# A change to a kernel

A Trainium2 kernel in raw Bass. Each change is traced through the code before it is run; then its result is given, and at the end why.

## The inputs

From the reference program:

~~~python
kernel_name = 'mk_macaron_d1_jaxref_r8_08ded8'
~~~

The reference program's inputs, by name, type and shape:

~~~text
L0_attn_x: float32 [8, 512, 256]
L0_attn_w_q: float32 [256, 2048]
L0_attn_w_kv: float32 [256, 1024]
L0_attn_w_dense: float32 [2048, 256]
L0_ffn_sim_matrix: float32 [256, 16]
L0_ffn_gates: float32 [16]
L0_ffn_q_proj: float32 [16, 256, 128]
L0_ffn_k_proj: float32 [16, 256, 128]
L0_ffn_v_proj: float32 [16, 256, 128]
L0_ffn_o_proj: float32 [16, 128, 256]
~~~

## The kernel

This version passes the check below. Parts that the changes do not touch are left out, as marked.

~~~python
from contextlib import ExitStack
import concourse.bass as bass
from concourse import mybir
ALU = mybir.AluOpType
ACT = mybir.ActivationFunctionType
AX = mybir.AxisListType
F32 = mybir.dt.float32
F32R = mybir.dt.float32r
BF16 = mybir.dt.bfloat16
F16 = mybir.dt.float16
P = 128
B, SEQ, C = 8, 512, 256
CK = C // P
QT = SEQ // P
TILES = B * QT
E, H = 16, 128
HEADS, GROUPS, D = 16, 4, 128
PER = HEADS // GROUPS
LN_EPS = 1e-5
NORM_MIN = 1e-12
SCALE = float(H) ** -0.5
MASKED = -1e30
QKV = 3 * H
OG = E // 2
RING = 4
STAGE_MIX, MIX_IN_FLIGHT = 10, 4
STAGE_OUT, OUT_IN_FLIGHT = 4, 2
AHEAD = 3
ON_POOL = (5, 9, 13)
class Resident:
    pass
def reach(eng, sem, value):
    if not isinstance(value, int) or value > 0:
        eng.wait_ge(sem, value)
def settle(eng):
    eng.nop(nofuse=True)
def tile_of(x, T):
    if isinstance(T, int):
        return x[:, T, :]
    return x[:, bass.ds(T, 1), :].rearrange("p a c -> p (a c)")
def as_f32(ap):
    return ap.bitcast(F32)
class Constants:
    def __init__(self, nc, ctx, m):
        def sb(n, shape):
            return ctx.enter_context(nc.sbuf_tensor(n, shape, F32))
        def sem(n):
            return ctx.enter_context(nc.semaphore(n))
        self.m = m
        self.sim = sb("sim", [P, CK, E])
        self.sq = sb("sim_sq", [P, CK, E])
        self.norm = sb("sim_norm", [P, E])
        self.rnorm = sb("sim_rnorm", [P, E])
        self.simn = sb("sim_unit", [P, CK, E])
        self.gate = sb("gate_rows", [P, E])
        self.loaded, self.filled, self.squared = sem("const_loaded"), sem("const_filled"), sem("sim_squared")
        self.summed, self.copied, self.clamped = sem("sim_summed"), sem("sim_copied"), sem("sim_clamped")
        self.powered, self.unit = sem("sim_powered"), sem("sim_unit_ready")
        self.hi, self.lo = sem("sim_hi_ready"), sem("sim_lo_ready")
        self.gexp, self.gsum = sem("gate_exp_ready"), sem("gate_sum_ready")
    def load(self, sp, sim_matrix, gates):
        sp.dma_start(self.sim[:], sim_matrix.rearrange("(k p) e -> p k e", p=P)).then_inc(self.loaded, 16)
        sp.dma_start(self.gate[:], gates.partition_broadcast(P)).then_inc(self.loaded, 16)
    def fill(self, pool, ones):
        m, filled = self.m, self.filled
# ... lines 66 to 75 left out
        pool.affine_select(out=m.mask[:], in_=m.mask[:], compare_op=ALU.is_ge, fill=MASKED, base=0,
                           pattern=[[-1, P]], channel_multiplier=1).then_inc(filled, 1)
        pool.tensor_scalar(m.rank[:], m.rank_i[:], 1.0 / 64, None, ALU.mult).then_inc(filled, 1)
        pool.wait_ge(filled, 10)
    def inverse_norm(self, pool):
# ... lines 81 to 90 left out
    def squares(self, dve):
        dve.wait_ge(self.loaded, 32)
        dve.tensor_tensor(self.sq[:], self.sim[:], self.sim[:], ALU.mult).then_inc(self.squared, 1)
# ... lines 94 to 98 left out
    def copy_sums(self, dve, sums):
        dve.wait_ge(self.summed, 1)
        dve.tensor_copy(self.norm[:], sums).then_inc(self.copied, 1)
    def units(self, dve):
# ... lines 103 to 105 left out
        last.then_inc(self.unit, 1)
    def split_lo(self, dve):
        dve.wait_ge(self.unit, 1)
        dve.wait_ge(self.hi, CK)
        for k in range(CK):
            last = dve.tensor_tensor(self.m.simw[:, k, E:2 * E], self.simn[:, k], as_f32(self.m.simw[:, k, 0:E]),
                                     ALU.subtract)
        last.then_inc(self.lo, 1)
    def gate_exps(self, act):
        act.wait_ge(self.loaded, 32)
        act.activation(self.gate[:], self.gate[:], ACT.Exp, scale=-1.0).then_inc(self.gexp, 1)
    def split_hi(self, act):
        act.wait_ge(self.unit, 1)
        for k in range(CK):
            act.activation(self.m.simw[:, k, 0:E], self.simn[:, k], ACT.Copy).then_inc(self.hi, 1)
def ffn_slots(eng, slot):
    for T in range(TILES + 2):
        slot(T, T % QT)
def inside(T, lag):
    return not isinstance(T, int) or 0 <= T - lag < TILES
def mix_bank(T, e):
    return (e if not inside(T, 2) else e + e // 2) % RING
def out_bank(T, g):
    return (g if not inside(T, 0) else 3 * g + 2) % RING
def lo_of(n):
    if n in ON_POOL:
        return "pool", ON_POOL.index(n) + 1
    return "dve", n + 1 - sum(i < n for i in ON_POOL)
def ffn(nc, m, name, const, sim_matrix, gates, q_proj, k_proj, v_proj, o_proj, x_in, out):
    with ExitStack() as ctx:
        def sb(n, shape, dt=F32):
            return ctx.enter_context(nc.sbuf_tensor(f"{name}_{n}", shape, dt))
        def ps(n):
            return ctx.enter_context(nc.psum_tensor(f"{name}_{n}", [P, 512], F32))
        def sem(n):
            return ctx.enter_context(nc.semaphore(f"{name}_{n}"))
        wm = sb("mix_weights", [P, E, 2, CK, QKV], F32R)
        wo = sb("out_weights", [P, OG, 2, 2 * C], F32R)
        stage_mix = nc.alloc_sbuf_tensor_at(f"{name}_mix_stage", [P, STAGE_MIX, CK * QKV], F32,
                                            offset=nc.sbuf_base - 4 * OG * 2 * 2 * C)
        stage_out = sb("out_stage", [P, STAGE_OUT, 2 * C])
# ... lines 147 to 149 left out
        rstd = sb("ln_rstd", [P, 2])
# ... lines 151 to 180 left out
        kT = sb("kT", [P, QT, 2, P], F32R)
# ... lines 182 to 193 left out
        tr = ps("transposes")
        sc = ps("scores")
        pt = ps("probs_av")
        if const:
            x_first, x_rest = [sem(f"x_first{i}") for i in range(3)], sem("x_rest")
        mix_loaded, out_loaded = m.mix_loaded, m.out_loaded
        w_hi, w_lo, w_lo_pool = m.w_hi, m.w_lo, m.w_lo_pool
# ... lines 201 to 207 left out
        mix_ready, mix_done, out_ready, out_done = sem("mix_rdy"), sem("mix_done"), sem("out_rdy"), sem("out_done")
# ... lines 209 to 216 left out
            stored = sem("stored")
        block = ctx.enter_context(nc.Block())
        def staged(eng, n):
            if n < E:
                rounds = nth * E // MIX_IN_FLIGHT + n // MIX_IN_FLIGHT + 1
                eng.wait_ge(mix_loaded[n % MIX_IN_FLIGHT], 48 * rounds)
            else:
                rounds = nth * OG // OUT_IN_FLIGHT + (n - E) // OUT_IN_FLIGHT + 1
                eng.wait_ge(out_loaded[(n - E) % OUT_IN_FLIGHT], 16 * rounds)
        def hi_done(eng, n):
            eng.wait_ge(w_hi, nth * (E + OG) + n + 1)
        def split_done(eng, n):
            where, count = lo_of(n)
            if where == "pool":
                eng.wait_ge(w_lo_pool, nth * len(ON_POOL) + count)
            else:
                eng.wait_ge(w_lo, nth * (E + OG - len(ON_POOL)) + count)
        def weight_halves(n):
            if n < E:
                return (stage_mix[:, n % STAGE_MIX, :], wm[:, n, 0].rearrange("p k n -> p (k n)"),
                        wm[:, n, 1].rearrange("p k n -> p (k n)"))
            return stage_out[:, (n - E) % STAGE_OUT, :], wo[:, n - E, 0], wo[:, n - E, 1]
# ... lines 239 to 246 left out
        def _(sp):
            def load_x(sp, sem, t0, t1):
                sp.dma_start(m.x[:, t0:t1, :], x_rows[:, t0:t1, :]).then_inc(sem, 16)
            def load_mix(e):
                if e >= STAGE_MIX:
                    split_done(sp, e - STAGE_MIX)
                if e >= MIX_IN_FLIGHT:
                    hi_done(sp, e - MIX_IN_FLIGHT)
                dst = stage_mix[:, e % STAGE_MIX].rearrange("p (k n) -> p k n", k=CK)
                for i, proj in enumerate((q_proj, k_proj, v_proj)):
                    sp.dma_start(dst[:, :, i * H:(i + 1) * H],
                                 proj[e].rearrange("(k p) h -> p k h", p=P)).then_inc(mix_loaded[e % MIX_IN_FLIGHT], 16)
            def load_out(g):
                if g >= STAGE_OUT:
                    split_done(sp, E + g - STAGE_OUT)
                if g >= OUT_IN_FLIGHT:
                    hi_done(sp, E + g - OUT_IN_FLIGHT)
                dst = stage_out[:, g % STAGE_OUT].rearrange("p (e c) -> p e c", e=2)
                sp.dma_start(dst, o_proj[2 * g:2 * g + 2].rearrange("e h c -> h e c")).then_inc(
                    out_loaded[g % OUT_IN_FLIGHT], 16)
            if const:
                x_rows = x_in.rearrange("b (t p) c -> p (b t) c", p=P)
                load_x(sp, x_first[0], 0, 1)
                const.load(sp, sim_matrix, gates)
            load_mix(0)
            if const:
                load_x(sp, x_first[1], 1, 2)
            load_mix(1)
            load_mix(2)
            if const:
                load_x(sp, x_first[2], 2, QT)
            for e in range(3, E):
                load_mix(e)
            for g in range(STAGE_OUT):
                load_out(g)
            if const:
                for b in range(1, B):
                    load_x(sp, x_rest, b * QT, (b + 1) * QT)
            for g in range(STAGE_OUT, OG):
                load_out(g)
            if out is not None:
                out_rows = out.rearrange("b (t p) c -> b p t c", p=P)
                with sp.Fori(0, B) as b:
                    sp.wait_ge(x_merged, b * QT + QT)
                    sp.dma_start(out_rows[bass.ds(b, 1)].rearrange("a p t c -> p (a t) c"),
                                 m.x[:, bass.ds(b * QT, QT), :]).then_inc(stored, 16)
                sp.wait_ge(stored, 16 * B)
        @block.tensor
        def _(pe):
            def bank_free(T, i):
# ... lines 297 to 299 left out
                elif not inside(T, 0) and (T > TILES or p >= 0):
                    pe.wait_ge(out_done, OG * (T - 2) + p + 1)
                elif p < 0:
                    if p == -1 and not inside(T, 0):
                        pe.wait_ge(out_done, OG * (T - 2))
                    else:
                        pe.wait_ge(mix_done, E * T + (-1, -1, 0, 1)[p])
                elif p % 3 == 2:
                    pe.wait_ge(out_done, OG * (T - 2) + p // 3 + 1)
                else:
                    pe.wait_ge(mix_done, E * T + p - p // 3 + 1)
# ... lines 311 to 318 left out
            def gate_dots(T, t):
                pe.wait_ge(yT_hi, T + 1)
                pe.wait_ge(yT_lo, T + 1)
                if const and isinstance(T, int) and T == 0:
                    pe.wait_ge(const.lo, 1)
                reach(pe, dot_read, T)
                for k in range(CK):
# ... lines 326 to 409 left out
        def _(dve):
            def ln_stats(T, t):
                if const and isinstance(T, int) and T < QT:
                    dve.wait_ge(x_first[min(T, 2)], 16)
                elif const:
                    dve.wait_ge(x_rest, 16 * (B - 1))
                dve.bn_stats(stats[:, t % 2], tile_of(m.x, T)).then_inc(stats_done, 1)
# ... lines 417 to 427 left out
            def split_y(T, t):
                dve.wait_ge(yT_hi, T + 1)
                dve.tensor_tensor(yT[:, t % 2, 1], tr[:, 0:C], as_f32(yT[:, t % 2, 0]), ALU.subtract).then_inc(yT_lo, 1)
# ... lines 431 to 441 left out
            def gate_top(T, t):
                dve.wait_ge(logit_done, 3 * T + 2)
                settle(dve)
                dve.max(top[:], logit[:]).then_inc(top_done, 1)
            def gate_key_top(T, t):
                dve.wait_ge(pool_gate, 9 * T + 6)
                settle(dve)
                dve.max(key_top[:], key[:]).then_inc(key_top_done, 1)
            def gate_kept(T, t):
                dve.wait_ge(pool_gate, 9 * T + 9)
                dve.wait_ge(g_exp_done, T + 1)
                dve.tensor_tensor(g_kept[:], g_exp[:], chosen[:], ALU.mult).then_inc(kept_done, 1)
            def gate_sum(T, t):
                dve.wait_ge(kept_done, T + 1)
                dve.tensor_reduce(g_sum[:], g_kept[:], AX.X, ALU.add).then_inc(logit_done, 1)
            def gate_rsum(T, t):
                dve.wait_ge(logit_done, 3 * T + 3)
                dve.reciprocal(g_rsum[:], g_sum[:]).then_inc(rsum_done, 1)
            def gate_weights(T, t):
                dve.wait_ge(rsum_done, T + 1)
                dve.tensor_scalar(w[:, t], g_kept[:], g_rsum[:, 0:1], None, ALU.mult).then_inc(w_done, 1)
# ... lines 463 to 501 left out
            def split_probs(T, t):
                n = (t + 1) * P
                dve.wait_ge(pt_hi, T + 1)
                dve.tensor_tensor(pT[:, 0:t + 1, 1], pt[:, 0:n].rearrange("p (j q) -> p j q", q=P),
                                  as_f32(pT[:, 0:t + 1, 0]), ALU.subtract).then_inc(pt_lo, 1)
            def prob_rsum(T, t):
                dve.wait_ge(exp_done, T + 1)
                dve.reciprocal(p_rsum[:], p_sum[:]).then_inc(p_rsum_done, 1)
            def output_weights(T, t):
                dve.wait_ge(p_rsum_done, T + 1)
                dve.tensor_scalar(w_out[:, t % 2], w[:, t], p_rsum[:, 0:1], 0.5, ALU.mult, ALU.mult).then_inc(w_out_done, 1)
            def sum_av(T, t):
                dve.wait_ge(av_ready, T + 1)
                dve.tensor_copy(av_half[:], pt[:, P:2 * P]).then_inc(av_half_done, 1)
                reach(dve, av_lo, T)
                dve.wait_ge(av_half_done, T + 1)
                dve.tensor_tensor(av[:], pt[:, 0:P], av_half[:], ALU.add).then_inc(av_done, 1)
# ... lines 519 to 570 left out
                            output_weights(T - 1, prev)
                        if e == 13:
                            sum_av(T - 1, prev)
            if const:
                const.squares(dve)
            ln_stats(0, 0)
            ln_aggregate(0, 0)
# ... lines 578 to 602 left out
        def _(act):
            def y_squares(T, t):
                act.wait_ge(y_done, T + 1)
                reach(act, ss_min_done, T - 1)
                reach(act, ss_done, T)
                act.activation(y_sq[:], y[:, t % 2], ACT.Square, accum_out=y_ss[:, t % 2:t % 2 + 1]).then_inc(ss_done, 1)
            def split_y(T, t):
                act.wait_ge(yT_tr, T + 1)
                act.activation(yT[:, t % 2, 0], tr[:, 0:C], ACT.Copy).then_inc(yT_hi, 1)
            def split_qk(T, t):
                act.wait_ge(qk_tr, T + 1)
                act.activation(qT[:, 0], tr[:, 0:P], ACT.Copy)
                act.activation(kT[:, t, 0], tr[:, P:2 * P], ACT.Copy).then_inc(qk_hi, 1)
# ... lines 616 to 619 left out
            def exponentials(T, t):
                n = (t + 1) * P
                act.wait_ge(scores_ready, T + 1)
                act.wait_ge(sbias_done, T + 1)
                reach(act, p_rsum_done, T)
                act.activation(prob[:, 0:n], sc[:, 0:n], ACT.Exp, bias=s_bias[:, 0:1], scale=SCALE,
                               accum_out=p_sum[:, 0:1]).then_inc(exp_done, 1)
            def split_probs(T, t):
                n = (t + 1) * P
                act.wait_ge(pt_tr, T + 1)
                act.activation(pT[:, 0:t + 1, 0], pt[:, 0:n].rearrange("p (j q) -> p j q", q=P), ACT.Copy).then_inc(pt_hi, 1)
            def split_weights(n):
                raw, hi, lo = weight_halves(n)
                staged(act, n)
                if n == E:
                    split_done(act, E - 1)
                    split_done(act, ON_POOL[-1])
                act.activation(hi, raw, ACT.Copy).then_inc(w_hi, 1)
            def slot(T, t):
                for e in range(E):
# ... lines 640 to 650 left out
                        exponentials(T - 1, (t + 3) % QT)
                    if e == 9 and inside(T, 1):
                        split_probs(T - 1, (t + 3) % QT)
            if const:
                const.gate_exps(act)
            y_squares(0, 0)
            split_y(0, 0)
# ... lines 658 to 666 left out
        def _(pool):
            def ln_rstd(T, t):
                pool.wait_ge(mv_done, T + 1)
                reach(pool, rstd_done, T)
                settle(pool)
                pool.tensor_scalar(var_eps[:], mv[:, t % 2, 1:2], LN_EPS, None, ALU.add).then_inc(var_done, 1)
                pool.wait_ge(var_done, T + 1)
                reach(pool, y_done, T - 1)
                pool.tensor_tensor(rstd[:, t % 2:t % 2 + 1], var_eps[:], m.power[:, 0:1], ALU.pow).then_inc(rstd_done, 1)
            def y_rnorm(T, t):
                pool.wait_ge(ss_done, T + 1)
                reach(pool, rn_done, T)
                settle(pool)
                pool.tensor_scalar(y_ss_min[:], y_ss[:, t % 2:t % 2 + 1], NORM_MIN ** 2, None, ALU.max).then_inc(ss_min_done, 1)
                pool.wait_ge(ss_min_done, T + 1)
                reach(pool, logit_done, 3 * (T - 2) + 2)
                pool.tensor_tensor(y_rn[:, t % 2:t % 2 + 1], y_ss_min[:], m.power[:, 0:1], ALU.pow).then_inc(rn_done, 1)
            def gate_choice(T, t):
# ... lines 685 to 688 left out
                settle(pool)
                pool.tensor_scalar(idle[:], top[:, 0:1], 0.0, None, ALU.is_le).then_inc(pool_gate, 1)
                pool.tensor_scalar(neg_max[:], top[:, 0:1], 0.0, -1.0, ALU.max, ALU.mult).then_inc(pool_gate, 1)
                pool.tensor_scalar(gated[:], logit[:], 0.0, None, ALU.max).then_inc(pool_gate, 1)
# ... lines 693 to 699 left out
            def gate_chosen(T, t):
                n = 9 * T
                pool.wait_ge(key_top_done, T + 1)
                pool.wait_ge(pool_gate, n + 7)
                settle(pool)
                pool.tensor_scalar(fallback[:], key[:], key_top[:, 1:2], idle[:, 0:1], ALU.is_ge, ALU.mult).then_inc(pool_gate, 1)
                pool.wait_ge(pool_gate, n + 8)
                pool.tensor_tensor(chosen[:], fallback[:], active[:], ALU.add).then_inc(pool_gate, 1)
# ... lines 708 to 766 left out
            gate_chosen(0, 0)
            y_rnorm(1, 1)
            ffn_slots(pool, slot)
HL = 2
K_COLS = GROUPS * D
PT_STEP = 3 * P
PT_COLS = 13 * P
LAST_LAG = 3
PROB_SCALE = 2.0 ** 15
PROB_AT = (0, P, 3 * P, 6 * P)
PROB_COLS = 10 * P
def load_attention_weights(nc, wq, wk, wv, wd, w_q, w_kv, w_dense):
    cols = 1024
    kv = w_kv.rearrange("(k p) n -> p k n", p=P)
    q = w_q.rearrange("(k p) n -> p k n", p=P)
    dense = w_dense.rearrange("(h p) c -> p h c", p=P)
    per = cols // C
    pieces = [(kv[:, k, 0:K_COLS], wk, k, 0, K_COLS) for k in range(CK)]
    pieces += [(kv[:, k, K_COLS:], wv, k, 0, K_COLS) for k in range(CK)]
    pieces += [(q[:, k, n:n + cols], wq, k, n, cols) for n in range(0, HEADS * D, cols) for k in range(CK)]
    pieces += [(dense[:, h:h + per, :], wd, 0, h * C, cols) for h in range(0, HEADS, per)]
    slots = 8
    with ExitStack() as ctx:
        stage = ctx.enter_context(nc.sbuf_tensor("attn_weight_stage", [P, slots, cols], F32))
        loaded = [ctx.enter_context(nc.semaphore(f"aw_loaded{i}")) for i in range(slots)]
        hi = ctx.enter_context(nc.semaphore("aw_hi"))
        lo = ctx.enter_context(nc.semaphore("aw_lo"))
        block = ctx.enter_context(nc.Block())
        @block.sync
        def _(sp):
            for n, (src, _, _, _, width) in enumerate(pieces):
                reach(sp, lo, n - slots + 1)
                dst = stage[:, n % slots, 0:width]
                if len(src.shape) == 3:
                    dst = dst.rearrange("p (h c) -> p h c", c=C)
                sp.dma_start(dst, src).then_inc(loaded[n % slots], 16)
        @block.scalar
        def _(act):
            for n, (_, dst, k, at, width) in enumerate(pieces):
                act.wait_ge(loaded[n % slots], 16 * (n // slots + 1))
                act.activation(dst[:, 0, k, at:at + width], stage[:, n % slots, 0:width], ACT.Copy).then_inc(hi, 1)
        @block.vector
        def _(dve):
            for n, (_, dst, k, at, width) in enumerate(pieces):
                dve.wait_ge(hi, n + 1)
                dve.tensor_tensor(dst[:, 1, k, at:at + width], stage[:, n % slots, 0:width],
                                  as_f32(dst[:, 0, k, at:at + width]), ALU.subtract).then_inc(lo, 1)
def projections(h):
    if h == 14:
        return {"B": ("q", 15), "C": ("z", 0), "D": ("z", 1), "E": ("z", 2), "F": ("z", 3)}
    if h == 15:
        return {"C": ("q", 0), "E": ("k", 0)}
    extra = {0: {"C": ("v", 0, 0), "D": ("v", 0, 1), "E": ("v", 0, 2)}, 1: {"C": ("v", 0, 3)}, 2: {"E": ("k", 1)},
             3: {"E": ("v", 1, 0)}, 4: {"E": ("v", 1, 1)}, 5: {"E": ("v", 1, 2)}, 6: {"E": ("v", 1, 3)},
             7: {"E": ("k", 2)}, 11: {"E": ("k", 3)}}
    return {"B": ("q", h + 1)} | extra.get(h, {})
PROLOGUE = [("z", 0), ("z", 1), ("z", 2), ("z", 3), ("q", 0), ("k", 0)]
NEXT_ITEM = [("z", 0), ("z", 1), ("z", 2), ("z", 3), ("q", 0), ("k", 0)]
USES = [(h, place, what) for h in range(HEADS) for place, what in sorted(projections(h).items())]
ITEM_USES = len(USES)
def use_index(b, h, place):
    n = [i for i, (uh, up, _) in enumerate(USES) if (uh, up) == (h, place)][0]
    return len(PROLOGUE) + ITEM_USES * b + n
# ... lines 830 to 834 left out
def attention_slots(slot):
    def run(eng):
        for b in range(B):
            for h in range(HEADS):
                slot(b, h)
        for h in range(LAST_LAG):
            slot(B, h)
    return run
def turn_of(i):
    return QT - 1 - i
# ... lines 845 to 847 left out
    if isinstance(b, int) and not 0 <= number < B * HEADS:
        return None
    return item, head, number
def attention(nc, m, w_q, w_kv, w_dense, out):
    with ExitStack() as ctx:
        def sb(n, shape, dt=F32):
            return ctx.enter_context(nc.sbuf_tensor(f"attn_{n}", shape, dt))
        def ps(n):
            return ctx.enter_context(nc.psum_tensor(f"attn_{n}", [P, 512], F32))
        def sem(n):
            return ctx.enter_context(nc.semaphore(f"attn_{n}"))
        wq = sb("wq", [P, HL, CK, HEADS * D], F32R)
        wk = sb("wk", [P, HL, CK, K_COLS], F32R)
        wv = sb("wv", [P, HL, CK, K_COLS], F32R)
        wd = sb("wd", [P, HL, 1, HEADS * C], F32R)
        load_attention_weights(nc, wq, wk, wv, wd, w_q, w_kv, w_dense)
        stats = sb("ln_stats", [P, QT, 6])
        mv = sb("ln_mean_var", [P, QT, 2])
        var_eps = sb("ln_var_eps", [P, QT])
        rstd = sb("ln_rstd", [P, QT])
        z = sb("z", [P, QT, C])
        zT = sb("zT", [P, HL, CK, SEQ], F32R)
        kT = sb("kT", [P, GROUPS, HL, SEQ], F32R)
        v = sb("v", [P, QT, HL, K_COLS], F32R)
        qT = sb("qT", [P, 2, HL, SEQ], F32R)
        s_bias = sb("score_neg_max", [P, 2, QT])
# ... lines 874 to 876 left out
        p_factor = sb("prob_factor", [P, 2, QT])
        prob = sb("probs", [P, HL * PROB_COLS], F16)
        turned = sb("turned", [P, 2, HL * PROB_COLS], F16)
        pT = sb("probsT", [P, HL, PT_COLS], F32R)
        cT = sb("ctxT", [P, 2, HL, SEQ], F32R)
        pj = [ps(f"projections{i}") for i in range(2)]
        sc = [ps(f"scores{i}") for i in range(QT - 1)]
        cx = ps("ctx")
# ... lines 885 to 890 left out
        t_landed, t_cast = [sem(f"turned{i}") for i in range(QT // 2)], sem("probsT")
        c_ready, c_hi, c_lo = sem("c_ready"), sem("c_hi"), sem("c_lo")
        d_ready, x_added = sem("d_ready"), sem("x_added")
        if out is not None:
            stored = sem("stored")
        block = ctx.enter_context(nc.Block())
        def use_halves(n, what):
            bank = pj[n % 2]
            if what[0] == "z":
                t = what[1]
                return (bank[:, 0:C].rearrange("p (k n) -> p k n", k=CK), zT[:, 0, :, t * P:(t + 1) * P],
                        zT[:, 1, :, t * P:(t + 1) * P])
            if what[0] == "q":
                return bank[:], qT[:, what[1] % 2, 0], qT[:, what[1] % 2, 1]
            if what[0] == "k":
                return bank[:], kT[:, what[1], 0], kT[:, what[1], 1]
            pair, j = what[1:]
            at = slice(pair * 2 * D, (pair + 1) * 2 * D)
            return bank[:, 0:2 * D], v[:, j, 0, at], v[:, j, 1, at]
        def prob_halves(i):
            at = HL * PROB_AT[i]
            return prob[:, at:at + HL * (i + 1) * P]
        def prob_half(half, i):
            return prob_halves(i).rearrange("p (j h k) -> p j h k", h=HL, k=P)[:, :, half]
        def landed(n, i):
            at = HL * PROB_AT[i]
            return turned[:, n % 2, at:at + HL * (i + 1) * P]
        def pair_of(i):
            return i // 2
        def pair_columns(buffer, pair):
            at, to = HL * PROB_AT[2 * pair], HL * (PROB_AT[2 * pair + 1] + (2 * pair + 2) * P)
            return buffer[:, at:to]
        def cast(i):
            blocks = pT[:].rearrange("p h (b q) -> p b h q", q=P)
            return blocks[:, i:i + 3 * i + 1:3]
        def scores_bank(i):
            return sc[turn_of(i) % (QT - 1)]
        def done_of(n, i):
            return QT * n + turn_of(i) + 1
        def has_projection(b, h, what):
            return not (isinstance(b, int) and (b == B or (b == B - 1 and h >= 14 and what in NEXT_ITEM)))
        @block.sync
        def _(sp):
            for n in range(B * HEADS):
                for pair in (1, 0):
                    sp.wait_ge(p_lo, done_of(n, 2 * pair))
                    reach(sp, t_cast, done_of(n - 2, 2 * pair))
                    sp.dma_start_transpose(pair_columns(turned[:, n % 2], pair).rearrange("p (j q) -> p j q", q=P),
                                           pair_columns(prob, pair)).then_inc(t_landed[pair], 16)
            if out is not None:
                out_rows = out.rearrange("b (t p) c -> b p t c", p=P)
                with sp.Fori(0, B) as b:
                    sp.wait_ge(x_added, b * 2 + 2)
                    sp.dma_start(out_rows[bass.ds(b, 1)].rearrange("a p t c -> p (a t) c"),
                                 m.x[:, bass.ds(b * QT, QT), :]).then_inc(stored, 16)
                sp.wait_ge(stored, 16 * B)
        @block.tensor
        def _(pe):
            def product(out_ap, stationary, moving, first, last):
                for n, (a, c) in enumerate(((0, 0), (1, 0), (0, 1))):
                    mm = pe.matmul(out_ap, stationary(a), moving(c), start=first and n == 0, stop=last and n == 2,
                                   skip_group_check=True)
                return mm
# ... lines 954 to 983 left out
            def attend(u):
# ... lines 985 to 990 left out
                if n == 0:
                    pe.wait_ge(zeroed, HL)
                reach(pe, c_lo, n)
                g = h // PER
# ... lines 995 to 1000 left out
            def dense(u, half):
                b, h, n = u
                if half == 0:
                    pe.wait_ge(c_lo, n + 1)
                if h == 0:
                    reach(pe, x_added, 2 * b - 1 + half)
                for t in (2 * half, 2 * half + 1):
                    mm = product(dn[half][:, (t % 2) * C:(t % 2 + 1) * C], lambda a: cT[:, h % 2, a, t * P:(t + 1) * P],
# ... lines 1009 to 1011 left out
            def slot(b, h):
                now, last = unit(b, h, 0), unit(b, h, LAST_LAG)
                def place(p):
                    what = projections(h).get(p)
                    if what and has_projection(b, h, what):
                        project(b + 1 if h >= 14 and what in NEXT_ITEM else b, use_index(b, h, p), what)
# ... lines 1018 to 1038 left out
        def _(dve):
            def layer_norm(b, t):
                T = b * QT + t
# ... lines 1042 to 1046 left out
            def layer_norm_apply(b, t):
                T = b * QT + t
                dve.wait_ge(rstd_done, T + 1)
                if not (isinstance(b, int) and b == 0):
                    dve.wait_ge(pj_ready, use_of(b - 1, ("z", t)) + 1)
                dve.tensor_scalar(z[:, t], tile_of(m.x, T), mv[:, t, 0:1], rstd[:, t:t + 1],
                                  ALU.subtract, ALU.mult).then_inc(z_done, 1)
            def split(n, what):
                raw, hi, lo = use_halves(n, what)
                dve.wait_ge(pj_hi, n + 1)
                if what[0] == "q":
                    dve.scalar_tensor_tensor(lo, raw, SCALE, as_f32(hi), ALU.mult, ALU.subtract).then_inc(pj_lo, 1)
                else:
                    dve.tensor_tensor(lo, raw, as_f32(hi), ALU.subtract).then_inc(pj_lo, 1)
# ... lines 1061 to 1073 left out
            def split_probs(u, i):
                _, h, n = u
                dve.wait_ge(p_hi, done_of(n, i))
                at, width = PROB_AT[i], (i + 1) * P
                dve.scalar_tensor_tensor(prob_half(1, i), expo[:, at:at + width].rearrange("p (j k) -> p j k", k=P),
                                         p_factor[:, h % 2, i:i + 1], prob_half(0, i),
                                         ALU.mult, ALU.subtract).then_inc(p_lo, 1)
# ... lines 1081 to 1085 left out
            def add_to_x(b):
                for half in range(2):
                    dve.wait_ge(d_ready, 2 * b + half + 1)
                    x = m.x[:, bass.ds(b * QT + 2 * half, 2), :].rearrange("p t c -> p (t c)") if not isinstance(b, int) \
                        else m.x[:, b * QT + 2 * half:b * QT + 2 * half + 2, :].rearrange("p t c -> p (t c)")
                    dve.tensor_tensor(x, x, dn[half][:], ALU.add).then_inc(x_added, 1)
            def slot(b, h):
                now, prev, last = unit(b, h, 0), unit(b, h, 1), unit(b, h, LAST_LAG)
                def place(p):
                    what = projections(h).get(p)
                    if what and has_projection(b, h, what):
                        split(use_index(b, h, p), what)
# ... lines 1098 to 1118 left out
                    if 9 <= h < 13:
                        layer_norm_apply(b + 1, h - 9)
                place("F")
                if h == LAST_LAG - 1 and last:
                    add_to_x(b - 1)
            for t in range(QT):
                layer_norm(0, t)
# ... lines 1126 to 1131 left out
        def _(act):
            def split(n, what):
                raw, hi, _ = use_halves(n, what)
                act.wait_ge(pj_ready, n + 1)
                act.activation(hi, raw, ACT.Copy, scale=SCALE if what[0] == "q" else 1.0).then_inc(pj_hi, 1)
            def exponential(u, i):
                _, h, n = u
                act.wait_ge(s_max, done_of(n, i))
                reach(act, p_lo, done_of(n - 1, i))
                at, width = PROB_AT[i], (i + 1) * P
                act.activation(expo[:, at:at + width], scores_bank(i)[:, 0:width], ACT.Exp, bias=s_bias[:, h % 2, i:i + 1],
                               accum_out=p_sum[:, h % 2, i:i + 1]).then_inc(e_done, 1)
            def split_probs(u, i):
                _, h, n = u
                act.wait_ge(r_done, 4 * n + 4 - i // 2 * 2)
                reach(act, t_landed[pair_of(i)], 16 * n)
                at, width = PROB_AT[i], (i + 1) * P
                act.activation(prob_half(0, i), expo[:, at:at + width].rearrange("p (j k) -> p j k", k=P), ACT.Copy,
                               scale=p_factor[:, h % 2, i:i + 1]).then_inc(p_hi, 1)
            def split_context(u):
                _, h, n = u
                act.wait_ge(c_ready, n + 1)
                act.activation(cT[:, h % 2, 0], cx[:], ACT.Copy, scale=1.0 / PROB_SCALE).then_inc(c_hi, 1)
            def slot(b, h):
                now, prev, last = unit(b, h, 0), unit(b, h, 1), unit(b, h, LAST_LAG)
                def place(p):
                    what = projections(h).get(p)
                    if what and has_projection(b, h, what):
                        split(use_index(b, h, p), what)
                if prev:
                    for i in reversed(range(QT)):
                        split_probs(prev, i)
                if last:
                    split_context(last)
                if now:
                    exponential(now, 3)
                    exponential(now, 2)
                place("B")
                if now:
                    exponential(now, 1)
                place("C")
                if now:
                    exponential(now, 0)
                place("D")
                place("E")
                place("F")
            for n, what in enumerate(PROLOGUE):
                split(n, what)
            attention_slots(slot)(act)
        @block.gpsimd
        def _(pool):
            def ln_rstd(b, t):
                T = b * QT + t
                pool.wait_ge(mv_done, T + 1)
                reach(pool, rstd_done, T - QT + 1)
                settle(pool)
                pool.tensor_scalar(var_eps[:, t:t + 1], mv[:, t, 1:2], LN_EPS, None, ALU.add).then_inc(var_done, 1)
                pool.wait_ge(var_done, T + 1)
                reach(pool, z_done, T - QT + 1)
                pool.tensor_tensor(rstd[:, t:t + 1], var_eps[:, t:t + 1], m.power[:, 0:1], ALU.pow).then_inc(rstd_done, 1)
            def cast_turned(u, i):
                b, h, n = u
                pool.wait_ge(t_landed[pair_of(i)], 16 * (n + 1))
                reach(pool, c_ready, n)
                pool.tensor_copy(cast(i), landed(n, i).rearrange("p (j h q) -> p j h q", h=HL, q=P)).then_inc(t_cast, 1)
            def slot(b, h):
                u = unit(b, h, 2)
                if u:
                    if u[2] + 1 < B * HEADS:
                        pool.wait_ge(p_lo, done_of(u[2] + 1, 0))
                    for i in reversed(range(QT)):
                        cast_turned(u, i)
                if 8 <= h < 12 and not (isinstance(b, int) and b >= B - 1):
                    ln_rstd(b + 1, h - 8)
            for half in range(HL):
                at = 3 * PT_STEP + 2 * P
                pool.memset(as_f32(pT[:, half, at:at + P]), 0.0).then_inc(zeroed, 1)
            for t in range(QT):
                ln_rstd(0, t)
            attention_slots(slot)(pool)
def program(nc, inputs, out, parts=("ffn1", "attn", "ffn2")):
    x_in, w_q, w_kv, w_dense, sim_matrix, gates, q_proj, k_proj, v_proj, o_proj = inputs
    with ExitStack() as ctx:
        def sb(n, shape, dt=F32):
            return ctx.enter_context(nc.sbuf_tensor(n, shape, dt))
        m = Resident()
        m.x = sb("x", [P, TILES, C])
        m.ident = sb("ident", [P, P])
        m.ident_bf = sb("ident_bf", [P, P], BF16)
        m.mask = sb("causal_mask", [P, P], BF16)
        m.power = sb("power", [P, E])
        m.rank_i = sb("rank_i", [P, E], mybir.dt.int32)
        m.rank = sb("rank", [P, E])
        m.sig = sb("sigmoid_gates", [P, E])
        m.simw = sb("sim_weights", [P, CK, 2 * E], F32R)
        m.mix_loaded = [ctx.enter_context(nc.semaphore(f"mix_loaded{i}")) for i in range(MIX_IN_FLIGHT)]
        m.out_loaded = [ctx.enter_context(nc.semaphore(f"out_loaded{i}")) for i in range(OUT_IN_FLIGHT)]
        m.w_hi, m.w_lo, m.w_lo_pool = [ctx.enter_context(nc.semaphore(n)) for n in ("w_hi", "w_lo", "w_lo_pool")]
        const = Constants(nc, ctx, m)
        ffn(nc, m, "ffn1", const, sim_matrix, gates, q_proj, k_proj, v_proj, o_proj, x_in, None if len(parts) > 1 else out)
        if "attn" in parts:
            attention(nc, m, w_q, w_kv, w_dense, None if "ffn2" in parts else out)
        if "ffn2" in parts:
            ffn(nc, m, "ffn2", None, None, None, q_proj, k_proj, v_proj, o_proj, None, out)
_INS = ["L0_attn_x", "L0_attn_w_q", "L0_attn_w_kv", "L0_attn_w_dense", "L0_ffn_sim_matrix", "L0_ffn_gates",
        "L0_ffn_q_proj", "L0_ffn_k_proj", "L0_ffn_v_proj", "L0_ffn_o_proj"]
def kernel(**inputs):
    import numpy as _np
    import concourse.bacc as _bacc
    from concourse import mybir as _mybir
    from concourse.bass_utils import run_bass_kernel_spmd as _run
    nc = _bacc.Bacc("TRN2", target_bir_lowering=False, num_devices=1)
    arrays, args = {}, []
    for name in _INS:
        a = _np.ascontiguousarray(inputs[name])
        arrays[f"in_{name}_dram"] = a
        args.append(nc.dram_tensor(f"in_{name}_dram", a.shape, _mybir.dt.from_np(a.dtype), kind="ExternalInput").ap())
    out = nc.dram_tensor("out_0_dram", (B, SEQ, C), F32, kind="ExternalOutput").ap()
    program(nc, args, out)
    r = _run(nc, [arrays], core_ids=[0])
    return r.results[0]["out_0_dram"]
~~~

## The check

Each version is built for the chip and then run in the instruction-level simulator with its race detector on. The run must end, and the outputs must be finite and agree with the reference within bounds. A version can fail by a data race, a semaphore race, a deadlock, NaN or inf, wrong values, a read of memory that it has not written, or a refusal by the build. The simulator fills memory that was never written with NaN and refuses most reads of bytes that still belong to an earlier tile.

## Change 1, to the kernel above

~~~diff
--- before.py
+++ after.py
@@ -1,3 +1,4 @@
+import math
 from contextlib import ExitStack
 import concourse.bass as bass
 from concourse import mybir
@@ -26,6 +27,7 @@
 STAGE_MIX, MIX_IN_FLIGHT = 10, 4
 STAGE_OUT, OUT_IN_FLIGHT = 4, 2
 AHEAD = 3
+EARLY_LO = (5, 6, 8, 9, 12, 13, 14, 15)
 ON_POOL = (5, 9, 13)
 class Resident:
     pass
@@ -40,6 +42,57 @@
     return x[:, bass.ds(T, 1), :].rearrange("p a c -> p (a c)")
 def as_f32(ap):
     return ap.bitcast(F32)
+HL = 2
+K_COLS = GROUPS * D
+Q_COLS = 1024
+EARLY = 8
+LATE = 4
+class AttentionWeights:
+    def __init__(self, nc, ctx, w_q, w_kv, w_dense):
+        kv = w_kv.rearrange("(k p) n -> p k n", p=P)
+        q = w_q.rearrange("(k p) n -> p k n", p=P)
+        dense = w_dense.rearrange("(h p) c -> p h c", p=P)
+        per = Q_COLS // C
+        self.pieces = [(kv[:, k, 0:K_COLS], "wk", k, 0, K_COLS) for k in range(CK)]
+        self.pieces += [(kv[:, k, K_COLS:], "wv", k, 0, K_COLS) for k in range(CK)]
+        self.pieces += [(q[:, k, n:n + Q_COLS], "wq", k, n, Q_COLS) for n in range(0, HEADS * D, Q_COLS) for k in range(CK)]
+        self.pieces += [(dense[:, h:h + per, :], "wd", 0, h * C, Q_COLS) for h in range(0, HEADS, per)]
+        self.loaded = [ctx.enter_context(nc.semaphore(f"aw_loaded{i}")) for i in range(EARLY)]
+        self.hi = ctx.enter_context(nc.semaphore("aw_hi"))
+        self.lo = ctx.enter_context(nc.semaphore("aw_lo"))
+    def shapes(self):
+        return {"kT": [P, GROUPS, HL, SEQ], "wk": [P, HL, CK, K_COLS], "wv": [P, HL, CK, K_COLS],
+                "wq": [P, HL, CK, HEADS * D]}
+    def words(self):
+        return sum(math.prod(shape[1:]) for shape in self.shapes().values())
+    def place(self, nc, at, small):
+        self.small = small
+        self.big = nc.alloc_sbuf_tensor_at("early_stage", [P, LATE, Q_COLS], F32, offset=at)
+        self.early, self.end = {}, {}
+        for name, shape in self.shapes().items():
+            size = 4 * math.prod(shape[1:])
+            if name != "kT":
+                self.early[name] = nc.alloc_sbuf_tensor_at(f"early_{name}", shape, F32R, offset=at)
+            at += size
+            self.end[name] = at
+    def parts(self, n, dst=None, stage=None):
+        _, name, k, col, width = self.pieces[n]
+        dst = self.early[name] if dst is None else dst
+        if n < EARLY:
+            stage = self.small[:, n] if n < LATE else self.big[:, n - LATE]
+        else:
+            stage = stage[:, (n - EARLY) % (LATE - 1)]
+        return stage[:, 0:width], dst[:, 0, k, col:col + width], dst[:, 1, k, col:col + width]
+    def wait_loaded(self, eng, n):
+        eng.wait_ge(self.loaded[n % EARLY], 16 * (n // EARLY + 1))
+    def split_hi(self, act, n, dst=None, stage=None):
+        raw, hi, _ = self.parts(n, dst, stage)
+        self.wait_loaded(act, n)
+        act.activation(hi, raw, ACT.Copy).then_inc(self.hi, 1)
+    def split_lo(self, dve, n, dst=None, stage=None):
+        raw, hi, lo = self.parts(n, dst, stage)
+        dve.wait_ge(self.hi, n + 1)
+        dve.tensor_tensor(lo, raw, as_f32(hi), ALU.subtract).then_inc(self.lo, 1)
 class Constants:
     def __init__(self, nc, ctx, m):
         def sb(n, shape):
@@ -131,7 +184,7 @@
     if n in ON_POOL:
         return "pool", ON_POOL.index(n) + 1
     return "dve", n + 1 - sum(i < n for i in ON_POOL)
-def ffn(nc, m, name, const, sim_matrix, gates, q_proj, k_proj, v_proj, o_proj, x_in, out):
+def ffn(nc, m, name, aw, sim_matrix, gates, q_proj, k_proj, v_proj, o_proj, x_in, out):
     with ExitStack() as ctx:
         def sb(n, shape, dt=F32):
             return ctx.enter_context(nc.sbuf_tensor(f"{name}_{n}", shape, dt))
@@ -139,6 +192,7 @@
             return ctx.enter_context(nc.psum_tensor(f"{name}_{n}", [P, 512], F32))
         def sem(n):
             return ctx.enter_context(nc.semaphore(f"{name}_{n}"))
+        at = nc.sbuf_base
         wm = sb("mix_weights", [P, E, 2, CK, QKV], F32R)
         wo = sb("out_weights", [P, OG, 2, 2 * C], F32R)
         stage_mix = nc.alloc_sbuf_tensor_at(f"{name}_mix_stage", [P, STAGE_MIX, CK * QKV], F32,
@@ -194,6 +248,9 @@
         tr = ps("transposes")
         sc = ps("scores")
         pt = ps("probs_av")
+        const = Constants(nc, ctx, m) if aw else None
+        if aw:
+            aw.place(nc, at, stage_out)
         if const:
             x_first, x_rest = [sem(f"x_first{i}") for i in range(3)], sem("x_rest")
         mix_loaded, out_loaded = m.mix_loaded, m.out_loaded
@@ -231,6 +288,11 @@
                 eng.wait_ge(w_lo_pool, nth * len(ON_POOL) + count)
             else:
                 eng.wait_ge(w_lo, nth * (E + OG - len(ON_POOL)) + count)
+        def last_tile_past(eng, size):
+            eng.wait_ge(mix_ready, E * (TILES - 1) + -(-size // (8 * CK * QKV)))
+        def early_split_hi(act, n):
+            last_tile_past(act, aw.end[aw.pieces[n][1]] - at)
+            aw.split_hi(act, n)
         def weight_halves(n):
             if n < E:
                 return (stage_mix[:, n % STAGE_MIX, :], wm[:, n, 0].rearrange("p k n -> p (k n)"),
@@ -284,6 +346,16 @@
                     load_x(sp, x_rest, b * QT, (b + 1) * QT)
             for g in range(STAGE_OUT, OG):
                 load_out(g)
+            if aw:
+                for n in range(EARLY):
+                    if n == 0:
+                        for g in range(OG - STAGE_OUT, OG):
+                            split_done(sp, E + g)
+                    if n == LATE:
+                        last_tile_past(sp, 4 * LATE * Q_COLS)
+                    src, _, _, _, width = aw.pieces[n]
+                    raw = aw.parts(n)[0]
+                    sp.dma_start(raw, src).then_inc(aw.loaded[n % EARLY], 16)
             if out is not None:
                 out_rows = out.rearrange("b (t p) c -> b p t c", p=P)
                 with sp.Fori(0, B) as b:
@@ -571,6 +643,8 @@
                             output_weights(T - 1, prev)
                         if e == 13:
                             sum_av(T - 1, prev)
+                    if aw and T == TILES and e in EARLY_LO:
+                        aw.split_lo(dve, EARLY_LO.index(e))
             if const:
                 const.squares(dve)
             ln_stats(0, 0)
@@ -651,6 +725,10 @@
                         exponentials(T - 1, (t + 3) % QT)
                     if e == 9 and inside(T, 1):
                         split_probs(T - 1, (t + 3) % QT)
+                    if aw and T == TILES - 1 and e >= E - LATE:
+                        early_split_hi(act, e - (E - LATE))
+                    if aw and T == TILES and e < EARLY - LATE:
+                        early_split_hi(act, LATE + e)
             if const:
                 const.gate_exps(act)
             y_squares(0, 0)
@@ -767,50 +845,12 @@
             gate_chosen(0, 0)
             y_rnorm(1, 1)
             ffn_slots(pool, slot)
-HL = 2
-K_COLS = GROUPS * D
 PT_STEP = 3 * P
 PT_COLS = 13 * P
 LAST_LAG = 3
 PROB_SCALE = 2.0 ** 15
 PROB_AT = (0, P, 3 * P, 6 * P)
 PROB_COLS = 10 * P
-def load_attention_weights(nc, wq, wk, wv, wd, w_q, w_kv, w_dense):
-    cols = 1024
-    kv = w_kv.rearrange("(k p) n -> p k n", p=P)
-    q = w_q.rearrange("(k p) n -> p k n", p=P)
-    dense = w_dense.rearrange("(h p) c -> p h c", p=P)
-    per = cols // C
-    pieces = [(kv[:, k, 0:K_COLS], wk, k, 0, K_COLS) for k in range(CK)]
-    pieces += [(kv[:, k, K_COLS:], wv, k, 0, K_COLS) for k in range(CK)]
-    pieces += [(q[:, k, n:n + cols], wq, k, n, cols) for n in range(0, HEADS * D, cols) for k in range(CK)]
-    pieces += [(dense[:, h:h + per, :], wd, 0, h * C, cols) for h in range(0, HEADS, per)]
-    slots = 8
-    with ExitStack() as ctx:
-        stage = ctx.enter_context(nc.sbuf_tensor("attn_weight_stage", [P, slots, cols], F32))
-        loaded = [ctx.enter_context(nc.semaphore(f"aw_loaded{i}")) for i in range(slots)]
-        hi = ctx.enter_context(nc.semaphore("aw_hi"))
-        lo = ctx.enter_context(nc.semaphore("aw_lo"))
-        block = ctx.enter_context(nc.Block())
-        @block.sync
-        def _(sp):
-            for n, (src, _, _, _, width) in enumerate(pieces):
-                reach(sp, lo, n - slots + 1)
-                dst = stage[:, n % slots, 0:width]
-                if len(src.shape) == 3:
-                    dst = dst.rearrange("p (h c) -> p h c", c=C)
-                sp.dma_start(dst, src).then_inc(loaded[n % slots], 16)
-        @block.scalar
-        def _(act):
-            for n, (_, dst, k, at, width) in enumerate(pieces):
-                act.wait_ge(loaded[n % slots], 16 * (n // slots + 1))
-                act.activation(dst[:, 0, k, at:at + width], stage[:, n % slots, 0:width], ACT.Copy).then_inc(hi, 1)
-        @block.vector
-        def _(dve):
-            for n, (_, dst, k, at, width) in enumerate(pieces):
-                dve.wait_ge(hi, n + 1)
-                dve.tensor_tensor(dst[:, 1, k, at:at + width], stage[:, n % slots, 0:width],
-                                  as_f32(dst[:, 0, k, at:at + width]), ALU.subtract).then_inc(lo, 1)
 def projections(h):
     if h == 14:
         return {"B": ("q", 15), "C": ("z", 0), "D": ("z", 1), "E": ("z", 2), "F": ("z", 3)}
@@ -848,7 +888,7 @@
     if isinstance(b, int) and not 0 <= number < B * HEADS:
         return None
     return item, head, number
-def attention(nc, m, w_q, w_kv, w_dense, out):
+def attention(nc, m, aw):
     with ExitStack() as ctx:
         def sb(n, shape, dt=F32):
             return ctx.enter_context(nc.sbuf_tensor(f"attn_{n}", shape, dt))
@@ -856,18 +896,16 @@
             return ctx.enter_context(nc.psum_tensor(f"attn_{n}", [P, 512], F32))
         def sem(n):
             return ctx.enter_context(nc.semaphore(f"attn_{n}"))
-        wq = sb("wq", [P, HL, CK, HEADS * D], F32R)
-        wk = sb("wk", [P, HL, CK, K_COLS], F32R)
-        wv = sb("wv", [P, HL, CK, K_COLS], F32R)
+        kT = nc.alloc_sbuf_tensor_at("attn_kT", [P, GROUPS, HL, SEQ], F32R, offset=nc.sbuf_base)
+        sb("early_space", [P, aw.words()])
+        wk, wv, wq = aw.early["wk"], aw.early["wv"], aw.early["wq"]
         wd = sb("wd", [P, HL, 1, HEADS * C], F32R)
-        load_attention_weights(nc, wq, wk, wv, wd, w_q, w_kv, w_dense)
         stats = sb("ln_stats", [P, QT, 6])
         mv = sb("ln_mean_var", [P, QT, 2])
         var_eps = sb("ln_var_eps", [P, QT])
         rstd = sb("ln_rstd", [P, QT])
         z = sb("z", [P, QT, C])
         zT = sb("zT", [P, HL, CK, SEQ], F32R)
-        kT = sb("kT", [P, GROUPS, HL, SEQ], F32R)
         v = sb("v", [P, QT, HL, K_COLS], F32R)
         qT = sb("qT", [P, 2, HL, SEQ], F32R)
         s_bias = sb("score_neg_max", [P, 2, QT])
@@ -877,6 +915,7 @@
         p_factor = sb("prob_factor", [P, 2, QT])
         prob = sb("probs", [P, HL * PROB_COLS], F16)
         turned = sb("turned", [P, 2, HL * PROB_COLS], F16)
+        stage = nc.alloc_sbuf_tensor_at("attn_dense_stage", [P, LATE - 1, Q_COLS], F32, offset=nc.sbuf_base)
         pT = sb("probsT", [P, HL, PT_COLS], F32R)
         cT = sb("ctxT", [P, 2, HL, SEQ], F32R)
         pj = [ps(f"projections{i}") for i in range(2)]
@@ -891,8 +930,6 @@
         t_landed, t_cast = [sem(f"turned{i}") for i in range(QT // 2)], sem("probsT")
         c_ready, c_hi, c_lo = sem("c_ready"), sem("c_hi"), sem("c_lo")
         d_ready, x_added = sem("d_ready"), sem("x_added")
-        if out is not None:
-            stored = sem("stored")
         block = ctx.enter_context(nc.Block())
         def use_halves(n, what):
             bank = pj[n % 2]
@@ -931,19 +968,17 @@
             return not (isinstance(b, int) and (b == B or (b == B - 1 and h >= 14 and what in NEXT_ITEM)))
         @block.sync
         def _(sp):
+            for n in range(EARLY, EARLY + LATE):
+                if n == EARLY + LATE - 1:
+                    sp.wait_ge(aw.lo, EARLY + 1)
+                sp.dma_start(aw.parts(n, wd, stage)[0].rearrange("p (h c) -> p h c", c=C),
+                             aw.pieces[n][0]).then_inc(aw.loaded[n % EARLY], 16)
             for n in range(B * HEADS):
                 for pair in (1, 0):
                     sp.wait_ge(p_lo, done_of(n, 2 * pair))
                     reach(sp, t_cast, done_of(n - 2, 2 * pair))
                     sp.dma_start_transpose(pair_columns(turned[:, n % 2], pair).rearrange("p (j q) -> p j q", q=P),
                                            pair_columns(prob, pair)).then_inc(t_landed[pair], 16)
-            if out is not None:
-                out_rows = out.rearrange("b (t p) c -> b p t c", p=P)
-                with sp.Fori(0, B) as b:
-                    sp.wait_ge(x_added, b * 2 + 2)
-                    sp.dma_start(out_rows[bass.ds(b, 1)].rearrange("a p t c -> p (a t) c"),
-                                 m.x[:, bass.ds(b * QT, QT), :]).then_inc(stored, 16)
-                sp.wait_ge(stored, 16 * B)
         @block.tensor
         def _(pe):
             def product(out_ap, stationary, moving, first, last):
@@ -1002,6 +1037,8 @@
                 b, h, n = u
                 if half == 0:
                     pe.wait_ge(c_lo, n + 1)
+                if n == 0:
+                    pe.wait_ge(aw.lo, EARLY + LATE)
                 if h == 0:
                     reach(pe, x_added, 2 * b - 1 + half)
                 for t in (2 * half, 2 * half + 1):
@@ -1119,6 +1156,9 @@
                     if 9 <= h < 13:
                         layer_norm_apply(b + 1, h - 9)
                 place("F")
+                if b == 0 and h < 2:
+                    for n in (EARLY + 2 * h, EARLY + 2 * h + 1):
+                        aw.split_lo(dve, n, wd, stage)
                 if h == LAST_LAG - 1 and last:
                     add_to_x(b - 1)
             for t in range(QT):
@@ -1175,6 +1215,9 @@
                 place("D")
                 place("E")
                 place("F")
+                if b == 0 and h < 2:
+                    for n in (EARLY + 2 * h, EARLY + 2 * h + 1):
+                        aw.split_hi(act, n, wd, stage)
             for n, what in enumerate(PROLOGUE):
                 split(n, what)
             attention_slots(slot)(act)
@@ -1203,13 +1246,14 @@
                         cast_turned(u, i)
                 if 8 <= h < 12 and not (isinstance(b, int) and b >= B - 1):
                     ln_rstd(b + 1, h - 8)
+            for t in range(QT):
+                ln_rstd(0, t)
+            pool.wait_ge(aw.lo, EARLY + LATE)
             for half in range(HL):
                 at = 3 * PT_STEP + 2 * P
                 pool.memset(as_f32(pT[:, half, at:at + P]), 0.0).then_inc(zeroed, 1)
-            for t in range(QT):
-                ln_rstd(0, t)
             attention_slots(slot)(pool)
-def program(nc, inputs, out, parts=("ffn1", "attn", "ffn2")):
+def program(nc, inputs, out):
     x_in, w_q, w_kv, w_dense, sim_matrix, gates, q_proj, k_proj, v_proj, o_proj = inputs
     with ExitStack() as ctx:
         def sb(n, shape, dt=F32):
@@ -1227,12 +1271,10 @@
         m.mix_loaded = [ctx.enter_context(nc.semaphore(f"mix_loaded{i}")) for i in range(MIX_IN_FLIGHT)]
         m.out_loaded = [ctx.enter_context(nc.semaphore(f"out_loaded{i}")) for i in range(OUT_IN_FLIGHT)]
         m.w_hi, m.w_lo, m.w_lo_pool = [ctx.enter_context(nc.semaphore(n)) for n in ("w_hi", "w_lo", "w_lo_pool")]
-        const = Constants(nc, ctx, m)
-        ffn(nc, m, "ffn1", const, sim_matrix, gates, q_proj, k_proj, v_proj, o_proj, x_in, None if len(parts) > 1 else out)
-        if "attn" in parts:
-            attention(nc, m, w_q, w_kv, w_dense, None if "ffn2" in parts else out)
-        if "ffn2" in parts:
-            ffn(nc, m, "ffn2", None, None, None, q_proj, k_proj, v_proj, o_proj, None, out)
+        m.aw = AttentionWeights(nc, ctx, w_q, w_kv, w_dense)
+        ffn(nc, m, "ffn1", m.aw, sim_matrix, gates, q_proj, k_proj, v_proj, o_proj, x_in, None)
+        attention(nc, m, m.aw)
+        ffn(nc, m, "ffn2", None, None, None, q_proj, k_proj, v_proj, o_proj, None, out)
 _INS = ["L0_attn_x", "L0_attn_w_q", "L0_attn_w_kv", "L0_attn_w_dense", "L0_ffn_sim_matrix", "L0_ffn_gates",
         "L0_ffn_q_proj", "L0_ffn_k_proj", "L0_ffn_v_proj", "L0_ffn_o_proj"]
 def kernel(**inputs):
~~~

### Trace

1. The diff, hunk by hunk.
- `import math`, `EARLY_LO`: constants.
- `AttentionWeights`: 12 pieces; semaphores `aw_loaded0..7`, `aw_hi`, `aw_lo`; aliases `early_stage`, `early_wk/wv/wq` placed from `at`.
- `ffn`: takes `aw`; `at = nc.sbuf_base` before `wm`; `Constants` built inside; `aw.place(nc, at, stage_out)`.
- `last_tile_past`, `early_split_hi`: waits on `mix_ready`.
- SP: eight early DMAs into `stage_out` and `early_stage`.
- DVE: `split_lo` at `T == TILES`. ACT: hi splits at `T` = 31 and 32.
- `load_attention_weights` removed, with its block and waits.
- `attention`: `attn_kT` alias, `early_space`, `attn_dense_stage` over `pT`; store path removed; four dense DMAs; PE wait on `aw.lo`; splits at `b == 0, h < 2`; pool memset moved behind a wait.
- `program`: `parts` removed.

2. Layout, in bytes per partition from `at`. One expert of `wm` is 2·2·384·4 = 6144, matching `8 * CK * QKV`; `wm` is 98304. `kT` takes 0–16384, `wk` 16384–24576, `wv` 24576–32768, `wq` 32768–65536. `early_stage` is 4·1024·4 = 16384, the `kT` range. All lie inside `wm`. `stage_mix` uses `nc.sbuf_base - 4*OG*2*2*C` after `wo`, so the base grows upward and `at` is the start of `wm`. With `Constants` moved into `ffn`, `attention` starts from the same base, so `attn_kT` sits at `at` and `early_space` (16384 words, 65536 bytes) covers all three weights. Attention space: the old `wq+wk+wv+kT` was also 65536, and the stage is an alias, so nothing grows.

3. Do the early writes overwrite experts that PE still reads? `mix_ready` is incremented in lines left out; its use suggests one count per expert, so tile 31, expert e gives 496+e+1. The SP wait at `n == LATE` is 496+ceil(16384/6144) = 499, experts 0–2, bytes 0–18432. `wk` ends at 24576: 500, experts 0–3. `wv`: ceil(5.33) = 6, 502, up to 36864. `wq`: ceil(10.67) = 11, 507, up to 67584. Each wait covers its range, and tile 31 is the last mix. DVE's lo write follows `dve.wait_ge(self.hi, n + 1)`, so it inherits the same ordering.

4. `stage_out` as `small`. It is `[P, 4, 512]`; pieces 0–3 have width 512. The last occupants are g = 4..7, and `split_done(sp, E + g)` for those runs before DMA 0. The lo split reads after the hi split, so both readers are finished. Each early piece has its own `loaded[n]`, waited at 16, so no two DMAs in flight share a count.

5. Can the ffn tail deadlock? ACT at T = 31, e = 12..15 splits pieces 0..3 and needs `mix_ready` ≥ 500 or 502, which belong to experts 3 and 5 of that slot. At T = 32, e = 0..3 it splits pieces 4..7, needing 507 and the SP DMAs behind 499. DVE at T = 32, e = 5, 6, 8, 9, 12..15 waits `hi` ≥ 1..8, all produced by e = 3 on ACT. `mix`, `bank_free` and the slots are partly left out; the printed lines form no cycle. `hi` and `lo` end ffn1 at 8.

6. Readers of the early weights in attention. The removed block ordered the splits before `project`; now the end of the ffn1 block does it, the boundary that already lets attention reuse ffn memory. `wk`, `wv`, `wq` are read under the names `early_wk` and so on, the names that wrote both halves for every k and column: pieces 0–1, 2–3, 4–7. `attn_kT` is written by the k splits before use, after `early_stage` is dead.

7. Dense staging. Slots are `(n - 8) % 3`: 0, 1, 2, 0. Piece 11 reuses slot 0 after `sp.wait_ge(aw.lo, EARLY + 1)` = 9, the lo split of piece 8. `wait_loaded` asks `loaded[0..3]` for 32; the first 16 landed in ffn1. `wd` columns are h·256 = 0, 1024, 2048, 3072, width 1024, filling 4096. `dense` waits `aw.lo` ≥ 12 at n == 0, so the read of `wd` is ordered.

8. Does SP block the transposes in a cycle? SP stops at `lo` ≥ 9 before its first transpose. DVE gives 9 at the end of slot (0,0), after ACT's hi 9 there; slot (0,0) has no `prev`, so no transpose is needed first. In slot (0,1), ACT's `split_probs` has `reach(act, t_landed, 16 * 0)`, which is skipped. ACT then splits 10 and 11, and DVE brings `lo` to 12 at the end of its slot (0,1). ACT's first transpose wait is 16 in slot (0,2), and SP is free by then.

9. Pool. `ln_rstd(0, t)` now comes first, so the prologue layer norm does not wait behind `pool.wait_ge(aw.lo, 12)`. Nothing in slots 0 and 1 needs the casts: `cast_turned` starts at slot 2 and `attend` appears to lag further (its call is left out). Pool reaches the wait, passes once DVE ends slot (0,1), and the chain resolves.

10. The stage over `pT`. The stage is 12288 bytes; `pT` is 2·1664·4 = 13312, allocated next at the same base. The memsets write columns 1408–1536: half 0 at bytes 5632–6144, inside stage slot 1; half 1 at 6656+5632 = 12288, just past the stage. Both follow the wait for 12, as do the casts on the same queue. `lo` 12 comes from the last DVE split, which waited `hi` ≥ 12. The Trainium skill's page "PSUM — Partial Sum Buffer" states that ScalarE and VectorE queues are strict FIFO and that an increment attached to an instruction fires at its completion, so the count of 12 includes all four splits. Does `attend` read `pT` bytes left by the stage? Casts write blocks i, i+3, …, 4i: {0}, {1,4}, {2,5,8}, {3,6,9,12}; block 11 is zeroed; 7 and 10 are never written. Reading those would already be refused in the passing version, where nothing wrote them under `pT`'s name.

11. Legality and names. Hi writes are ACT `Copy` into F32R from F32 SBUF; lo is a DVE subtract with both inputs from partition 0. DMAs are F32 to F32, no cast on SP. `out` is no longer named in `attention`'s printed lines. `nth` is defined in lines left out; if it derives from `const` it could precede the new `const =` line, and the diff leaves that region unchanged apart from placing `const` before its printed first use, so this stays open. The semaphore count shifts: ten now live through ffn, while the eleven of `Constants` no longer live in attention; the core has 256, of which some are reserved.

12. Weighing. Every new overwrite has a matching wait, and no cycle was found. The riskiest new access is the hi write into `early_wq` over `wm` experts 5–10, closed by `last_tile_past(act, aw.end[...] - at)` at 507; next is the stage under `pT`, closed by `pool.wait_ge(aw.lo, EARLY + LATE)`. Residual risks are the unseen counting of `mix_ready` and a deadlock in hidden slot code. The forecast is a pass.

Verdict before the run: it passes the check (chance of passing: 66 in 100).

### Result

The version passed the check. It also gave the right result on a Trainium2 chip.

## Why change 1 passed

A near version read memory that it had not written, or went out of bounds:

~~~text
RuntimeError: Attempt to read data for sbuf tensor attn_wq (id: 78) accessed memory that's potentially conflicting with
  - early_wq_53 (line 73, 
~~~

From that version to this one:

~~~diff
--- before.py
+++ after.py
@@ -64,4 +64,6 @@
         return {"kT": [P, GROUPS, HL, SEQ], "wk": [P, HL, CK, K_COLS], "wv": [P, HL, CK, K_COLS],
                 "wq": [P, HL, CK, HEADS * D]}
+    def words(self):
+        return sum(math.prod(shape[1:]) for shape in self.shapes().values())
     def place(self, nc, at, small):
         self.small = small
@@ -895,5 +897,7 @@
         def sem(n):
             return ctx.enter_context(nc.semaphore(f"attn_{n}"))
-        kT, wk, wv, wq = [sb(n, shape, F32R) for n, shape in aw.shapes().items()]
+        kT = nc.alloc_sbuf_tensor_at("attn_kT", [P, GROUPS, HL, SEQ], F32R, offset=nc.sbuf_base)
+        sb("early_space", [P, aw.words()])
+        wk, wv, wq = aw.early["wk"], aw.early["wv"], aw.early["wq"]
         wd = sb("wd", [P, HL, 1, HEADS * C], F32R)
         stats = sb("ln_stats", [P, QT, 6])
~~~

The most fragile place is the hand-over of the early weights from `ffn1` to `attention`. `split_hi` and `split_lo` write `wk`, `wv` and `wq` through `self.early[name]`, tensors placed at `at` + 16384, 24576 and 32768.

The deciding rule is the simulator's, stated in the check and visible in the message: most reads are refused while the bytes belong to an earlier tensor.

The near version allocated fresh tensors with `kT, wk, wv, wq = [sb(n, shape, F32R) for n, shape in aw.shapes().items()]`. So `attn_wq` lay over the bytes of `early_wq`, but nothing ever wrote it under that name. The message names this pair: a read of `attn_wq` conflicting with `early_wq_53`. The reader is likely a q projection in `project`, which is left out.

This version keeps the writers' handles: `wk, wv, wq = aw.early["wk"], aw.early["wv"], aw.early["wq"]`. `sb("early_space", [P, aw.words()])` reserves the 65536 bytes, so `wd` lands behind them. `attn_kT` can be a new name because the k splits write it.

Before the change, `load_attention_weights` wrote the same `wq` that was later read. The near version's addresses appear to coincide, so it may give right values on a chip (not run).

The overwrite of `wm` is closed by `last_tile_past`: `mix_ready` ≥ 499, 500, 502, 507.

The trace in hindsight. Step 6 decided it: the weights are read under the names that wrote them. Step 2 supplied the common base. Step 12 did not rank this hand-over among the risks, though the near version failed there.

Step 11 is false in "the eleven of `Constants`": there are twelve semaphores (3+3+2+2+2).

Steps 3, 5, 8 and 9 rested on left-out lines (`mix_ready` counting, slot code, `attend`). Step 10's closing remark on blocks 7 and 10 rested on the unseen `attend`.

The result settles the doubts on `nth`, on the `mix_ready` counts and on a deadlock in hidden slot code.

To carry over. When a change writes a buffer early through an `alloc_sbuf_tensor_at` alias and reads it in a later block, check that the reader uses the handle that wrote it, and that a separate allocation reserves those bytes. Most reads of a fresh tensor at the same address, before anything is written under its name, are refused by the simulator.
